# A change to a kernel

A Trainium2 kernel in raw Bass. Each change is traced through the code before it is run; then its result is given, and at the end why.

## The inputs

From the reference program:

~~~python
kernel_name = 'mk_gnn_preln_d4_gnn_r32_7e2ba3'
~~~

The reference program's inputs, by name, type and shape:

~~~text
x: float32 [3125, 128]
src: int32 [100000]
dst: int32 [100000]
edge_attr_16: float32 [100000, 16]
L0_gnn_Wl: float32 [128, 128]
L0_gnn_bl: float32 [128]
L0_gnn_Wr: float32 [128, 128]
L0_gnn_br: float32 [128]
L1_gnn_W: float32 [128, 128]
L1_gnn_a: float32 [4, 80]
L2_gnn_Ws: float32 [5, 128, 128]
L2_gnn_bs: float32 [5, 128]
L3_gnn_W: float32 [128, 128]
L3_gnn_b: float32 [128]
~~~

## The kernel

This version passes the check below. Parts that the changes do not touch are left out, as marked.

~~~python
import concourse.bass as bass
from concourse import mybir
from concourse.alu_op_type import AluOpType as ALU
from contextlib import ExitStack
import numpy as np
F32 = mybir.dt.float32
F16 = mybir.dt.float16
BF16 = mybir.dt.bfloat16
I32 = mybir.dt.int32
I16 = mybir.dt.int16
ACT = mybir.ActivationFunctionType
AX = mybir.AxisListType
P = 128
NODES = 3125
EDGES = 100000
D = 128
TILES = -(-NODES // P)
PAD_NODES = P * TILES
STEPS = -(-EDGES // P)
PAD_EDGES = P * STEPS
HEADS, HEAD_D, EDGE_F = 4, 32, 16
ROUNDS = 5
RING = 2
K = 17
CHUNKS = STEPS // K
LOOPS = CHUNKS // RING
assert K * CHUNKS == STEPS and LOOPS * RING == CHUNKS
KP = 3
KG = K - KP
PARTS = 3
HOT_TILES = 5
HOT_GROUPS = TILES // HOT_TILES
assert HOT_TILES * HOT_GROUPS == TILES
FETCHED = CHUNKS * KP
BIG = 3.4028234e38
# ... lines 36 to 39 left out
WIDE = D + HEADS
# ... lines 41 to 46 left out
P_SAGE, P_ATT, P_MAX, P_GCN_S, P_GCN_D = 0, 1, 2, 2 + ROUNDS, 3 + ROUNDS
J_L, J_R, J_WH, J_CONV, J_GCN = 0, 1, 2, 3, 3 + ROUNDS
class Steps:
    def __init__(self, eng, sem):
        self.eng, self.sem, self.n, self.at, self.outer = eng, sem, 0, None, []
    def __call__(self, ins):
        self.begin(ins)
        self.wait()
    def begin(self, ins):
        ins.then_inc(self.sem, 1)
        self.n += 1
    def wait(self):
        self.eng.wait_ge(self.sem, self.value())
# ... lines 60 to 68 left out
def build(nc, x, src, dst, edge_attr, Wl, Wr, W1, W2T, W3T, bl, br, b2, b3, att, out):
    es = ExitStack()
    with es:
        def sb(name, shape, dt=F32):
            return es.enter_context(nc.sbuf_tensor(name, shape, dt))
# ... lines 74 to 77 left out
        src_term_table = nc.dram_tensor("src_term_table", (PAD_NODES, HEADS), F32).ap()
# ... lines 79 to 84 left out
        X = sb("X", [P, TILES, D])
        H = sb("H", [P, TILES, D])
        R = sb("R", [P, TILES, D])
        U = sb("U", [P, TILES, D])
        V = sb("V", [P, TILES, D])
# ... lines 90 to 92 left out
        key = sb("key", [P, STEPS])
        dst_f = sb("dst_f", [P, STEPS])
        cont = [sb("cont_s", [P, STEPS]), sb("cont_d", [P, STEPS])]
        limit = sb("limit", [P, STEPS])
        sorted_sb = sb("sorted_sb", [P, STEPS, PAYLOAD])
        terms = sb("terms", [P, STEPS, HEADS])
        dst_hi, dst_lo = (terms[:].rearrange("p s h -> p (s h)")[:, h * STEPS:(h + 1) * STEPS] for h in range(2))
# ... lines 100 to 122 left out
        parts = take([TILES, PARTS, WIDE], BF16)
        fetched = take([KP, PARTS * WIDE])
        in_v = V[:].rearrange("p t d -> p (t d)").bitcast(BF16)
        HOT_SIZE = HOT_TILES * KP * P
        node_hot = [sb(f"node_hot{g}", [P, HOT_TILES, KP * P], BF16)[:] for g in range(2)] \
            + [in_v[:, g * HOT_SIZE:(g + 1) * HOT_SIZE].rearrange("p (t e) -> p t e", t=HOT_TILES)
               for g in range(HOT_GROUPS - 2)]
        ids_row = [sb(f"ids_row{s}", [P, KP * P], I16) for s in range(RING)]
        id_columns = sb("id_columns", [P, FETCHED])
        id_rows = sb("id_rows", [P, P], I16)
        node_id = sb("node_id", [P, TILES])
        gathered = [sb(f"gathered{s}", [P, K, WIDE]) for s in range(RING)]
        scanned = [sb(f"scanned{s}", [P, K, D]) for s in range(RING)]
        index_ring = [sb(f"index_ring{s}", [P, K], I32) for s in range(RING)]
        hi_hot = [scanned[s][:].rearrange("p k d -> p (k d)").bitcast(F16)[:, 0:K * P]
                  .rearrange("p (k n) -> p k n", k=K) for s in range(RING)]
        in_r = R[:].rearrange("p t d -> p (t d)").bitcast(F16)
# ... lines 140 to 153 left out
        place_products = gathered[0][:].rearrange("p k w -> p (k w)")[:, 0:K * TILES]\
            .rearrange("p (k t) -> p k t", k=K)
        attr_products = gathered[1][:].rearrange("p k w -> p (k w)")[:, 0:K * HEADS * EDGE_F]\
            .rearrange("p (k h f) -> p k h f", k=K, h=HEADS)
# ... lines 158 to 167 left out
        key0_i = [sb("key0_s", [P, 1], I32), sb("key0_d", [P, 1], I32)]
        key_before_f = sb("key_before_f", [P, 1])
        key_before_i = sb("key_before_i", [P, 1], I32)
# ... lines 171 to 174 left out
        tmp_1 = sb("tmp_1", [P, 1])
# ... lines 176 to 178 left out
        state = sb("state", [P, D])
        joined_T = sb("joined_T", [P, P + 1])
        fix_rows = sb("fix_rows", [P, D])
        logit = sb("logit", [P, K, HEADS])
        top = sb("top", [P, K])
        stat = sb("stat", [P, TILES])
# ... lines 185 to 190 stand in the diff
        bias_2 = sb("bias_2", [P, ROUNDS, D])
        att_w = sb("att_w", [P, HEADS, 2 * HEAD_D + EDGE_F])
        bank = [es.enter_context(nc.psum_tensor(f"bank{b}", [P, 512], F32)) for b in range(8)]
        delta_ps = bank[0][:, 0:TILES * (K + 1)].rearrange("p (t k) -> p t k", k=K + 1)
        place_ps = bank[1][:, 0:K * TILES].rearrange("p (k t) -> p k t", k=K)
        same_ps = [bank[3 + s][:, :].rearrange("p (j e) -> p j e", j=GROUP) for s in range(RING)]
# ... lines 197 to 237 left out
        key0_made = sem("key0_made")
# ... lines 239 to 243 left out
        gathering = sem("gathering")
# ... lines 245 to 272 left out
        src_terms_loaded = sem("src_terms_loaded")
        first_terms_read = sem("first_terms_read")
# ... lines 275 to 277 left out
        ids_stored = sem("ids_stored")
        parts_ready = sem("parts_ready")
        ids_loaded = [sem(f"ids_loaded{s}") for s in range(RING)]
        node_hot_made = sem("node_hot_made")
        node_hot_used = sem("node_hot_used")
# ... lines 283 to 292 left out
        chunk = lambda n: bass.ds(n * K, K)
        ID_SPANS = [(a, min(P, FETCHED - a)) for a in range(0, FETCHED, P)]
        @block.sync
        def _(sp):
# ... lines 297 to 300 left out
            with nc.allow_non_contiguous_dma(reason="one word of each partition"):
                sp.dma_start(key_before_i[1:P, :], per_edge(dst)[0:P - 1, STEPS - 1:STEPS]).then_inc(edges_loaded, 16)
            sp.dma_start(X[:], by_node(x)).then_inc(x_loaded, 16)
            for tile, a in ((w_l[:], Wl), (w_r[:], Wr), (w_1[:], W1), (w_3[:], W3T),
                            (w_2[:], W2T.rearrange("r i o -> i r o")),
                            (bias_l[:], bl.broadcast_to([P, D])), (bias_r[:], br.broadcast_to([P, D])),
                            (bias_3[:], b3.broadcast_to([P, D])),
                            (bias_2[:].rearrange("p r d -> p (r d)"), b2.broadcast_to([P, ROUNDS * D])),
                            (att_w[:].rearrange("p h a -> p (h a)"),
                             att.broadcast_to([P, HEADS * (2 * HEAD_D + EDGE_F)]))):
                sp.dma_start(tile, a).then_inc(weights_loaded, 16)
            sp.dma_start(src_term_at_start[0:PAD_EDGES, :].rearrange("(p s) h -> p (s h)", s=STEPS),
                         terms[:].rearrange("p s h -> p (s h)")).then_inc(zeros_stored, 16)
            for r in running:
                sp.dma_start(r[ZERO_ROW:ZERO_ROW + 1, :], terms[0:1, 0:D // HEADS, :].rearrange("p s h -> p (s h)"))\
                    .then_inc(zeros_stored, 16)
                sp.dma_start(r[SPARE:SCAN_ROWS, :], terms[:, 0:D // HEADS, :].rearrange("p s h -> p (s h)"))\
                    .then_inc(zeros_stored, 16)
            sp.sem_inc(payload_free, RING)
            with sp.Fori(0, LOOPS) as i:
# ... lines 321 to 327 left out
            def store_ids(order):
                for c, (a, m) in enumerate(ID_SPANS):
                    sp.wait_ge(id_rows_made, order * len(ID_SPANS) + c + 1)
                    sp.dma_start(fetched_ids[order][a:a + m, :], id_rows[0:m, :]).then_inc(ids_stored, 16)
            def store_ends(order):
                sp.wait_ge(ends_made, order + 1)
                with nc.allow_non_contiguous_dma(reason="a word of each node"):
                    sp.dma_start(by_node(end_table[order]), end[order][:].unsqueeze(2)).then_inc(ends_stored, 16)
            store_ends(0)
            def store_table(groups_before, rows):
                for g, (a, m) in enumerate(TILE_GROUPS):
                    sp.wait_ge(table_ready, groups_before + g + 1)
                    sp.dma_start(by_node(table)[:, a:a + m, :], rows[:, a:a + m, :]).then_inc(table_stored, 16)
            def store_running(pass_no, order):
                with sp.Fori(0, LOOPS) as i:
                    for s in range(RING):
                        n = i * RING + s + pass_no * CHUNKS
                        sp.wait_ge(chunk_scanned, n + 1)
                        sp.dma_start(running_pk[order][:, bass.ds((i * RING + s) * (K * D), K * D)],
                                     scanned[s][:].rearrange("p k d -> p (k d)")).then_inc(running_stored, 16)
                        sp.wait_ge(running_stored, (n + 1) * 16)
                        sp.sem_inc(scan_slot_free, 1)
            sp.sem_inc(scan_slot_free, RING)
# ... lines 351 to 363 stand in the diff
                .then_inc(src_terms_loaded, 16)
            store_running(P_ATT, 0)
            store_table(NTG, U)
            with sp.Fori(0, ROUNDS - 1) as r:
                store_running(r + P_MAX, 1)
                store_table((r + 2) * NTG, U)
            store_running(P_MAX + ROUNDS - 1, 1)
            store_table((ROUNDS + 1) * NTG, H)
            store_running(P_GCN_S, 0)
            store_running(P_GCN_D, 1)
            sp.wait_ge(out_ready, 1)
            sp.dma_start(by_node(out), X[:]).then_inc(out_stored, 16)
            sp.wait_ge(out_stored, 16)
            sp.wait_ge(zeros_stored, 16 * 5)
            sp.wait_ge(table_stored, 16 * NTG * (ROUNDS + 2))
        @block.gpsimd
        def _(pool):
            pool.iota(iota_i[:], pattern=[[1, P]], base=0, channel_multiplier=0).then_inc(iota_made, 1)
            pool.iota(row_i[:], pattern=[[0, 1]], base=0, channel_multiplier=1).then_inc(iota_made, 1)
            def gather(out_, table_, index, done):
                pool.indirect_dma_start(out=out_, out_offset=None, in_=table_,
                                        in_offset=bass.IndirectOffsetOnAxis(ap=index, axis=0)).then_inc(done, 16)
            def scatter(table_, index, rows, done):
                pool.indirect_dma_start(out=table_, out_offset=bass.IndirectOffsetOnAxis(ap=index, axis=0),
                                        in_=rows, in_offset=None).then_inc(done, 16)
            with pool.Fori(0, LOOPS) as i:
# ... lines 390 to 395 left out
            def read_first_ends(order):
                pool.wait_ge(ends_stored, 16 * (order + 1))
                pool.wait_ge(key0_made, order + 1)
                gather(end_of_first[order][:], end_table[order], key0_i[order][:], first_ends_read)
            def gather_edges(pass_no, order, table_, width):
                with pool.Fori(0, LOOPS) as i:
                    for s in range(RING):
                        n = i * RING + s + pass_no * CHUNKS
                        pool.wait_ge(rows_free, n + 1)
                        pool.tensor_copy(index_ring[s][:], ids[order][:, chunk(i * RING + s)]).then_inc(index_copied, 1)
                        pool.wait_ge(index_copied, n + 1)
                        pool.sem_inc(gathering, 1)
                        for k in range(KG):
                            gather(gathered[s][:, k, 0:width], table_, index_ring[s][:, k:k + 1], rows_gathered[s])
            def read_nodes(pass_no, order):
                pool.wait_ge(scan_slot_free, (pass_no + 1) * CHUNKS + RING)
                pool.sem_inc(gathering, 1)
                gather(fix_rows[:], running[order], fix_row[order][:], fix_read)
                pool.wait_ge(fix_made, pass_no + 1)
                pool.sem_inc(gathering, 1)
                scatter(running[order], fix_row[order][:], fix_rows[:], fix_written)
                pool.wait_ge(fix_written, (pass_no + 1) * 16)
                pool.sem_inc(gathering, 1)
                for g, (a, m) in enumerate(TILE_GROUPS):
                    for t in range(a, a + m):
                        gather(R[:, t, :], running[order], last_row[order][:, t:t + 1], nodes_read[g])
            pool.wait_ge(zeros_stored, 16 * 5)
            read_first_ends(0)
# ... lines 424 to 436 stand in the diff
            pool.wait_ge(table_stored, 16 * NTG * 2)
            with pool.Fori(0, ROUNDS - 1) as r:
                gather_edges(r + P_MAX, 1, table, D)
                read_nodes(r + P_MAX, 1)
                pool.wait_ge(table_stored, r * (16 * NTG) + 16 * NTG * 3)
            gather_edges(P_MAX + ROUNDS - 1, 1, table, D)
            read_nodes(P_MAX + ROUNDS - 1, 1)
            pool.wait_ge(table_stored, 16 * NTG * (ROUNDS + 2))
            gather_edges(P_GCN_S, 0, table, D)
            read_nodes(P_GCN_S, 0)
            gather_edges(P_GCN_D, 1, table, D)
            read_nodes(P_GCN_D, 1)
        @block.tensor
        def _(pe):
            def count_begin(order):
                nc.tensor.matmul(count_ps[order], zeros_b[:], zeros_b[:, 0:TILES], start=True, stop=False)
            def count_chunk(order, m, s, his, los):
                pe.wait_ge(count_hot_made, m + 1 + order * CHUNKS)
# ... lines 455 to 463 left out
            with pe.Fori(0, LOOPS) as i:
# ... lines 465 to 467 left out
            def offsets(n):
                pe.wait_ge(totals_made, n)
                nc.tensor.matmul(offset_ps, later[:], tmp_1[:], start=True, stop=True).then_inc(offsets_made, 1)
            offsets(1)
            pe.sem_inc(group_placed, RING)
            with pe.Fori(0, LOOPS) as i:
# ... lines 474 to 515 left out
            def transpose_ids(order):
                for c, (a, m) in enumerate(ID_SPANS):
                    pe.wait_ge(id_columns_made, order * len(ID_SPANS) + c + 1)
                    nc.tensor.transpose(id_rows_ps[0:m, :], id_columns[:, a:a + m], ident[:]).then_inc(id_rows_T_made, 1)
            def fetch(pass_no, width, beside=None):
                def body(i, s):
                    n = i * RING + s + pass_no * CHUNKS
                    pe.wait_ge(fetched_copied, n + 1)
                    for g in range(HOT_GROUPS):
                        pe.wait_ge(node_hot_made, n * HOT_GROUPS + g + 1)
                        for b in range(HOT_TILES):
                            t = g * HOT_TILES + b
                            for j in range(KP):
                                last = nc.tensor.matmul(fetched_ps[s][j][:, 0:PARTS * width],
                                                        node_hot[g][:, b, j * P:(j + 1) * P], parts[:, t, :, 0:width],
                                                        start=t == 0, stop=t == TILES - 1)
                        last.then_inc(node_hot_used, 1)
                if beside:
                    pe.wait_ge(parts_ready, pass_no + 1)
                    for s in range(RING):
                        body(0, s)
                    with pe.Fori(0, LOOPS - 1) as i:
# ... lines 538 to 540 left out
                    for s in range(RING):
                        beside((LOOPS - 1) * RING + s, s)
                    return
                with pe.Fori(0, LOOPS) as i:
                    pe.wait_ge(parts_ready, pass_no + 1)
                    for s in range(RING):
                        body(i, s)
            pe.sem_inc(node_hot_used, HOT_GROUPS)
# ... lines 549 to 573 left out
            def join(pass_no):
                pe.wait_ge(state_ready, pass_no + 1)
                nc.tensor.transpose(state_T_ps, state[:], ident[:]).then_inc(state_T_made, 1)
                pe.wait_ge(joined_T_made, pass_no + 1)
                nc.tensor.transpose(joined_ps, joined_T[:, 0:P], ident[:]).then_inc(joined_made, 1)
            inputs = lambda n: (lambda g: pe.wait_ge(product_input, n) if g == 0 else None)
            pe.wait_ge(weights_loaded, 160)
            product(J_L, H, w_l[:], inputs(1))
            count_begin(1)
# ... lines 583 to 592 stand in the diff
            product(J_CONV, H, w_2[:, 0, :], inputs(4))
            with pe.Fori(0, ROUNDS - 1) as r:
                fetch(r + P_MAX, D)
                join(r + P_MAX)
                product(r + J_CONV + 1, R, w_2[:, bass.ds(r + 1, 1), :].rearrange("p a o -> p (a o)"),
                        lambda g: pe.wait_ge(silu_made, r * NTG + g + 1))
            for pass_no in (P_MAX + ROUNDS - 1, P_GCN_S, P_GCN_D):
                fetch(pass_no, D)
                join(pass_no)
            product(J_GCN, R, w_3[:], inputs(5))
        @block.scalar
        def _(act):
            act.wait_ge(constants_made, 1)
            act.sem_inc(hot_T_copied, RING)
            with act.Fori(0, LOOPS) as i:
# ... lines 608 to 623 left out
                    act.wait_ge(product_made, job * NTG + max(g - RING + 1, 0))
                nc.scalar.activation(hT[g % RING][:, 0:m, :], hT_ps[g % RING][:, 0:m, :], ACT.Copy)\
                    .then_inc(tiles_T_copied, 1)
            def product(job):
                for g in range(NTG):
                    transposed(job, g)
# ... lines 630 to 642 stand in the diff
                    act.wait_ge(node_hot_used, n * HOT_GROUPS + 2 * HOT_GROUPS)
                    act.wait_ge(fetched_summed, n + 1)
                    for j in range(KP):
                        last = nc.scalar.activation(fetched[:, j, 0:PARTS * width], fetched_ps[s][j][:, 0:PARTS * width],
# ... lines 647 to 653 stand in the diff
                with act.Fori(0, LOOPS - 1) as i:
                    for s in range(RING):
# ... lines 656 to 676 stand in the diff
                        act.wait_ge(nodes_read[g], r * (16 * m) + 16 * m * (P_MAX + 1))
# ... lines 678 to 687 stand in the diff
            nc.scalar.activation(U[:], U[:], ACT.Gelu).then_inc(gelu_made, 1)
        @block.vector
        def _(dve):
            v = nc.vector
            step = Steps(dve, vec)
            tiles = lambda a: a[:].unsqueeze(2).broadcast_to([P, TILES, D])
            step(v.memset(terms[:], 0.0))
            step(v.memset(key_before_i[:], -1))
# ... lines 696 to 707 left out
            step(v.tensor_scalar(ident[:], iota[:], row[:], None, ALU.is_equal))
            step(v.tensor_scalar(ident_b[:], iota[:], row[:], None, ALU.is_equal))
# ... lines 710 to 712 left out
            def split(ids_i, ids_f, hi, lo):
                step(v.tensor_copy(ids_f[:], ids_i[:]))
                step(v.tensor_scalar(sorted_sb[:, :, 0].bitcast(I32), ids_f[:], 1.0 / TILES, -0.48, ALU.mult, ALU.add))
                step(v.tensor_copy(hi[:, 0:STEPS], sorted_sb[:, :, 0].bitcast(I32)))
                step(v.scalar_tensor_tensor(out=lo[:, 0:STEPS], in0=hi[:, 0:STEPS], scalar=-float(TILES), in1=ids_f[:],
                                            op0=ALU.mult, op1=ALU.add))
            split(src_i, key, src_hi, src_lo)
            def one_hot(hot, width, value, n):
                return v.tensor_tensor(hot, iota[:, 0:width].unsqueeze(1).broadcast_to([P, K, width]),
                                       value[:, chunk(n)].unsqueeze(2).broadcast_to([P, K, width]), ALU.is_equal)
            with dve.Fori(0, LOOPS) as i:
# ... lines 724 to 729 left out
            split(dst_i, dst_f, dst_hi, dst_lo)
            def bounds(order):
                step(v.tensor_tensor_scan(end[order][:], ones[:, 0:TILES], degree[order][:], 0.0, ALU.mult, ALU.add))
                step(v.tensor_copy(tmp_1[:], end[order][:, TILES - 1:TILES]))
                dve.sem_inc(totals_made, 1)
                dve.wait_ge(offsets_made, order + 1)
                step(v.tensor_copy(tmp_2[:], offset_ps))
                step(v.tensor_scalar(end[order][:], end[order][:], tmp_2[:], None, ALU.add))
                step(v.tensor_tensor(start[order][:], end[order][:], degree[order][:], ALU.subtract))
                step(v.tensor_scalar(has_edges[order][:], degree[order][:], 0.0, None, ALU.is_gt))
                step(v.tensor_scalar(tmp_t[:], end[order][:], -1.0 - ZERO_ROW, None, ALU.add))
                step(v.tensor_tensor(tmp_t[:], tmp_t[:], has_edges[order][:], ALU.mult))
                step(v.tensor_scalar(last_row[order][:], tmp_t[:], float(ZERO_ROW), None, ALU.add))
                dve.sem_inc(ends_made, 1)
            dve.wait_ge(counted, 1)
            step(v.tensor_copy(degree[0][:], count_ps[0]))
            bounds(0)
            step(v.tensor_scalar(tmp_1[:], row[:], float(TILES), float(PAD_EDGES), ALU.mult, ALU.add))
            step(v.tensor_scalar(spare_row[:], iota[:, 0:TILES], tmp_1[:], None, ALU.add))
            step(v.tensor_tensor(tmp_t[:], start[0][:], spare_row[:], ALU.subtract))
            step(v.tensor_tensor(tmp_t[:], tmp_t[:], has_edges[0][:], ALU.mult))
# ... lines 751 to 761 left out
            with dve.Fori(0, LOOPS) as i:
                step.enter(i, 9 * RING)
                for s in range(RING):
# ... lines 765 to 767 left out
                    step(v.tensor_tensor_scan(place_tables[s][:].rearrange("p t k -> p (t k)"),
                                              not_first[:].rearrange("p t k -> p (t k)"),
                                              bank[0][:, 0:TILES * (K + 1)], 0.0, ALU.mult, ALU.add))
                    step(v.tensor_copy(place_next[:], place_tables[s][:, :, K]))
                    step(v.tensor_copy(place_parts[s][:, 0], place_tables[s][:]))
                    step(v.tensor_tensor(place_parts[s][:, 1], place_tables[s][:], place_parts[s][:, 0], ALU.subtract))
# ... lines 774 to 784 left out
                    v.tensor_copy(payload[s][:, :, 1], key[:, chunk(n)])
                    for g, (a, m) in enumerate(STEP_GROUPS):
# ... lines 787 to 789 left out
                        v.tensor_tensor(same_hi[r][:, 0:m, :], same_ps[r][:, 0:m, :],
                                        later[:].unsqueeze(1).broadcast_to([P, m, P]), ALU.mult)\
                            .then_inc(same_masked, 1)
                    dve.wait_ge(group_placed, n * NSG + NSG + RING)
                    step(v.tensor_tensor(place_products, place_ps, lo_hot[s], ALU.mult))
                    dve.sem_inc(places_read, 1)
                    step(v.tensor_reduce(place_sums[:], place_products, AX.X, ALU.add))
                    step(v.tensor_scalar(index_ring[s][:], place_sums[:], float(HALF), None, ALU.add))
                    dve.sem_inc(payload_made, 1)
                step.leave(LOOPS)
            def normalise(n):
                step(v.tensor_reduce(stat[:], X[:], AX.X, ALU.add))
                step(v.tensor_scalar(stat[:], stat[:], 1.0 / D, None, ALU.mult))
                step(v.tensor_tensor(H[:], X[:], tiles(stat), ALU.subtract))
                step(v.tensor_tensor(V[:], H[:], H[:], ALU.mult))
                step(v.tensor_reduce(stat[:], V[:], AX.X, ALU.add))
                step(v.tensor_scalar(stat[:], stat[:], 1.0 / D, 1e-5, ALU.mult, ALU.add))
                dve.sem_inc(squares_summed, 1)
                dve.wait_ge(roots_made, n)
                step(v.reciprocal(stat[:], stat2[:]))
                step(v.scalar_tensor_tensor(out=H[:], in0=H[:], scalar=0.0, in1=tiles(stat), op0=ALU.max, op1=ALU.mult))
            def read_product(job, add):
                for g, (a, m) in enumerate(TILE_GROUPS):
                    dve.wait_ge(product_made, job * NTG + g + 1)
                    to, got = U[:, a:a + m, :], prod_ps[g % RING][:, 0:m, :]
# ... lines 815 to 822 left out
            bias = lambda b: (lambda a, m: b.unsqueeze(1).broadcast_to([P, m, D]))
# ... lines 824 to 827 left out
            def node_rows_of_steps(order):
                step(v.tensor_copy(id_columns[:].rearrange("p (c j) -> p c j", j=KP),
                                   ids[order][:].rearrange("p (c k) -> p c k", k=K)[:, :, KG:K]))
                for c, (a, m) in enumerate(ID_SPANS):
                    n = order * len(ID_SPANS) + c
                    dve.sem_inc(id_columns_made, 1)
                    dve.wait_ge(id_rows_T_made, n + 1)
                    if n:
                        dve.wait_ge(ids_stored, 16 * n)
                    step(v.tensor_copy(id_rows[0:m, :], id_rows_ps[0:m, :]))
                    dve.sem_inc(id_rows_made, 1)
            def make_parts(pieces):
                for a, rows, rest in pieces:
                    part = lambda c: parts[:, :, c, a:a + rows.shape[-1]]
                    step(v.tensor_copy(part(0), rows))
                    step(v.tensor_tensor(rest, rows, part(0), ALU.subtract))
                    step(v.tensor_copy(part(1), rest))
                    step(v.tensor_tensor(rest, rest, part(1), ALU.subtract))
                    step(v.tensor_copy(part(2), rest))
                dve.sem_inc(parts_ready, 1)
            def runs(order, before):
                v.tensor_tensor(cont[order][:, 1:], key[:, 1:], key[:, 0:STEPS - 1], ALU.is_equal)
                v.tensor_tensor(cont[order][:, 0:1], key[:, 0:1], before, ALU.is_equal)
                step(v.tensor_copy(key0_i[order][:], key[:, 0:1]))
            def fixes(order):
                dve.wait_ge(first_ends_read, 16 * (order + 1))
                step(v.tensor_scalar(tmp_1[:], row[:], float(STEPS), float(STEPS), ALU.mult, ALU.add))
                step(v.tensor_tensor(tmp_2[:], end_of_first[order][:], tmp_1[:], ALU.is_le))
                step(v.tensor_tensor(tmp_2[:], tmp_2[:], cont[order][:, 0:1], ALU.mult))
                step(v.tensor_scalar(tmp_1[:], row[:], float(SPARE), None, ALU.add))
                step(v.scalar_tensor_tensor(out=tmp_3[:], in0=end_of_first[order][:], scalar=-1.0,
                                            in1=tmp_1[:], op0=ALU.add, op1=ALU.subtract))
                step(v.tensor_tensor(tmp_3[:], tmp_3[:], tmp_2[:], ALU.mult))
                step(v.tensor_tensor(fix_row[order][:], tmp_3[:], tmp_1[:], ALU.add))
                step(v.tensor_reduce(tmp_1[:], cont[order][:], AX.X, ALU.min))
                step(v.tensor_scalar(diag[:], ident[:], tmp_1[:], None, ALU.mult))
# ... lines 864 to 866 left out
                if order:
                    step(v.tensor_scalar(unbroken_limit[:], unbroken[1][:], -0.5, None, ALU.add))
                    step(v.tensor_scalar(unbroken_limit[:], unbroken_limit[:], BIG, 2.0, ALU.mult, ALU.mult))
            dve.wait_ge(sorted_loaded, 32)
            step(v.tensor_copy(dst_i[:], sorted_sb[:, :, 0]))
            dve.sem_inc(rows_free, RING)
            step(v.tensor_copy(key[:], sorted_sb[:, :, 1]))
            runs(0, key_before_f[:])
# ... lines 875 to 917 stand in the diff
                    dve.wait_ge(fetched_copied, n + 1 + RING)
                    rows = gathered[s][:, KG:K, 0:width]
                    part = lambda c: fetched[:, :, c * width:(c + 1) * width]
                    step(v.tensor_tensor(rows, part(0), part(1), ALU.add))
                    step(v.tensor_tensor(rows, rows, part(2), ALU.add))
                    dve.sem_inc(fetched_summed, 1)
                    if beside:
# ... lines 925 to 932 stand in the diff
                        step.wait()
# ... lines 934 to 947 stand in the diff
                    for s in range(RING):
                        body(i, s, True)
                    step.leave(LOOPS - 1)
                for s in range(RING):
                    body(LOOPS - 1, s, False)
                step.wait()
                dve.sem_inc(state_ready, 1)
                dve.wait_ge(state_T_made, pass_no + 1)
                across = unbroken[order] if op == ALU.add else unbroken_limit
                step(v.tensor_tensor_scan(joined_T[:, 1:], across[:], state_T_ps, neutral, reset, op))
                dve.sem_inc(joined_T_made, 1)
                dve.wait_ge(joined_made, pass_no + 1)
                dve.wait_ge(fix_read, (pass_no + 1) * 16)
                step(v.tensor_tensor(fix_rows[:], fix_rows[:], joined_ps, op))
                dve.sem_inc(fix_made, 1)
            def nodes(pass_no):
# ... lines 964 to 972 stand in the diff
            step(v.tensor_tensor(R[:], R[:], tiles(tmp_t), ALU.mult))
            dve.sem_inc(product_input, 1)
            drained(read_product(J_R, lambda a, m: U[:, a:a + m, :]))
            product_done(J_R)
            step(v.tensor_scalar(U[:], U[:], 0.0, None, ALU.max))
            step(v.tensor_tensor(V[:], U[:], U[:], ALU.mult))
            step(v.tensor_reduce(stat[:], V[:], AX.X, ALU.add))
# ... lines 980 to 982 left out
            step(v.reciprocal(stat[:], stat[:]))
            step(v.tensor_tensor(U[:], U[:], tiles(stat), ALU.mult))
            step(v.tensor_tensor(X[:], X[:], U[:], ALU.add))
# ... lines 986 to 988 left out
            product_done(J_WH)
            for term, a0 in ((dst_term, HEAD_D), (src_term, 0)):
                for h in range(HEADS):
                    step(v.tensor_tensor(V[:, :, h * HEAD_D:(h + 1) * HEAD_D], U[:, :, h * HEAD_D:(h + 1) * HEAD_D],
                                         att_w[:, h, a0:a0 + HEAD_D].unsqueeze(1).broadcast_to([P, TILES, HEAD_D]),
# ... lines 994 to 1010 stand in the diff
            scan_edges(P_ATT, 0, ALU.add, cont[0], attention)
            nodes(P_ATT)
            step(v.tensor_scalar(V[:], R[:], 0.0, None, ALU.min))
            dve.sem_inc(elu_input, 1)
            dve.wait_ge(elu_exp, 1)
            step(v.tensor_scalar(V[:], V[:], -1.0, None, ALU.add))
            step(v.scalar_tensor_tensor(out=R[:], in0=R[:], scalar=0.0, in1=V[:], op0=ALU.max, op1=ALU.add))
# ... lines 1018 to 1043 stand in the diff
            scan_edges(P_GCN_D, 1, ALU.add, cont[1])
            nodes(P_GCN_D)
            step(v.tensor_tensor(R[:], R[:], U[:], ALU.add))
            step(v.tensor_tensor(stat[:], degree[0][:], degree[1][:], ALU.add))
            step(v.tensor_scalar(stat[:], stat[:], 1.0, None, ALU.max))
            dve.sem_inc(squares_summed, 1)
            dve.wait_ge(roots_made, 6)
            step(v.reciprocal(stat[:], stat2[:]))
            step(v.tensor_tensor(R[:], R[:], tiles(stat), ALU.mult))
# ... lines 1053 to 1055 left out
            step(v.tensor_tensor(U[:], U[:], H[:], ALU.add))
            dve.sem_inc(gelu_input, 1)
            dve.wait_ge(gelu_made, 1)
            step(v.tensor_tensor(X[:], X[:], U[:], ALU.add))
# ... lines 1060 to 1062 left out
def kernel(**inputs):
# ... lines 1064 to 1067 left out
    def padded(values, rows, fill):
        more = np.full((rows - values.shape[0],) + values.shape[1:], fill, values.dtype)
# ... lines 1070 to 1088 left out
~~~

## The check

Each version is built for the chip and then run in the instruction-level simulator with its race detector on. The run must end, and the outputs must be finite and agree with the reference within bounds. A version can fail by a data race, a semaphore race, a deadlock, NaN or inf, wrong values, a read of memory that it has not written, or a refusal by the build. The simulator fills memory that was never written with NaN and refuses most reads of bytes that still belong to an earlier tile.

## Change 1, to the kernel above

~~~diff
--- before.py
+++ after.py
@@ -185,6 +185,7 @@
         stat2 = sb("stat2", [P, TILES])
         dst_term = sb("dst_term", [P, TILES, HEADS])
         src_term = sb("src_term", [P, TILES, HEADS])
+        first_terms = sb("first_terms", [P, HEADS])
         w_l, w_r, w_1, w_3 = (sb(n, [P, D]) for n in ("w_l", "w_r", "w_1", "w_3"))
         w_2 = sb("w_2", [P, ROUNDS, D])
         bias_l, bias_r, bias_3 = (sb(n, [P, D]) for n in ("bias_l", "bias_r", "bias_3"))
@@ -351,13 +352,13 @@
             store_ids(0)
             store_table(0, H)
             store_running(P_SAGE, 0)
+            store_ends(1)
+            store_ids(1)
             sp.wait_ge(src_terms_ready, 1)
             with nc.allow_non_contiguous_dma(reason="four words of each node"):
                 sp.dma_start(by_node(src_term_table), src_term[:]).then_inc(src_terms_stored, 16)
                 sp.dma_start(by_node(wide_table)[:, :, 0:D], U[:]).then_inc(wide_stored, 16)
                 sp.dma_start(by_node(wide_table)[:, :, D:WIDE], dst_term[:]).then_inc(wide_stored, 16)
-            store_ends(1)
-            store_ids(1)
             sp.wait_ge(src_terms_scattered, 16 * TILES)
             sp.dma_start(terms[:].rearrange("p s h -> p (s h)"),
                          src_term_at_start[0:PAD_EDGES, :].rearrange("(p s) h -> p (s h)", s=STEPS))\
@@ -424,13 +425,13 @@
             pool.wait_ge(table_stored, 16 * NTG)
             gather_edges(P_SAGE, 0, table, D)
             read_nodes(P_SAGE, 0)
+            read_first_ends(1)
             pool.wait_ge(src_terms_ready, 1)
             for t in range(TILES):
                 scatter(src_term_at_start, start_row[:, t:t + 1], src_term[:, t, :], src_terms_scattered)
             pool.wait_ge(src_terms_stored, 16)
-            pool.wait_ge(src_terms_loaded, 16)
-            gather(terms[:, 0, :], src_term_table, key0_i[0][:], first_terms_read)
-            read_first_ends(1)
+            pool.sem_inc(gathering, 1)
+            gather(first_terms[:], src_term_table, key0_i[0][:], first_terms_read)
             pool.wait_ge(wide_stored, 32)
             gather_edges(P_ATT, 0, wide_table, WIDE)
             read_nodes(P_ATT, 0)
@@ -583,10 +584,10 @@
             fetch(P_SAGE, D, lambda m, s: count_chunk(1, m, s, dhi_hot, dlo_hot))
             count_end(1)
             join(P_SAGE)
+            offsets(2)
+            transpose_ids(1)
             product(J_R, R, w_r[:], inputs(2))
             product(J_WH, H, w_1[:], inputs(3))
-            offsets(2)
-            transpose_ids(1)
             spread_unbroken(1)
             fetch(P_ATT, WIDE)
             join(P_ATT)
@@ -630,13 +631,10 @@
             def root(n):
                 act.wait_ge(squares_summed, n)
                 nc.scalar.activation(stat2[:], stat[:], ACT.Sqrt).then_inc(roots_made, 1)
-            def load_ids(pass_no, order, m, s):
+            def load_ids(order, m, s):
                 act.dma_start(ids_row[s][:], fetched_ids[order].rearrange("(a c) p -> a (c p)", a=1)
                               [:, bass.ds(m * (KP * P), KP * P)].broadcast_to([P, KP * P])).then_inc(ids_loaded[s], 16)
-            def copy_fetched(pass_no, order, width, attend=False):
-                act.wait_ge(ids_stored, 16 * len(ID_SPANS) * (order + 1))
-                for s in range(RING):
-                    load_ids(pass_no, order, s, s)
+            def copy_fetched(pass_no, order, width, next_order, attend=False):
                 def body(i, s, ahead):
                     m = i * RING + s
                     n = m + pass_no * CHUNKS
@@ -647,7 +645,7 @@
                                                     ACT.Copy)
                     last.then_inc(fetched_copied, 1)
                     if ahead:
-                        load_ids(pass_no, order, m + RING, s)
+                        load_ids(order, m + RING, s)
                     if attend:
                         act.wait_ge(logits_shifted, m + 1)
                         nc.scalar.activation(logit[:], logit[:], ACT.Exp).then_inc(exps_made, 1)
@@ -656,21 +654,27 @@
                         body(i, s, True)
                 for s in range(RING):
                     body(LOOPS - 1, s, False)
+                    if next_order is not None:
+                        load_ids(next_order, s, s)
             act.sem_inc(fetched_copied, RING)
             root(1)
             product(J_L)
-            copy_fetched(P_SAGE, 0, D)
+            act.wait_ge(ids_stored, 16 * len(ID_SPANS))
+            for s in range(RING):
+                load_ids(0, s, s)
+            copy_fetched(P_SAGE, 0, D, 0)
             product(J_R)
             root(2)
             root(3)
             product(J_WH)
-            copy_fetched(P_ATT, 0, WIDE, attend=True)
+            act.wait_ge(ids_stored, 16 * len(ID_SPANS) * 2)
+            copy_fetched(P_ATT, 0, WIDE, 1, attend=True)
             act.wait_ge(elu_input, 1)
             nc.scalar.activation(V[:], V[:], ACT.Exp).then_inc(elu_exp, 1)
             root(4)
             product(J_CONV)
             with act.Fori(0, ROUNDS - 1) as r:
-                copy_fetched(r + P_MAX, 1, D)
+                copy_fetched(r + P_MAX, 1, D, 1)
                 for g in range(NTG + 1):
                     if g < NTG:
                         a, m = TILE_GROUPS[g]
@@ -678,10 +682,10 @@
                         nc.scalar.activation(R[:, a:a + m, :], R[:, a:a + m, :], ACT.Silu).then_inc(silu_made, 1)
                     if g >= 1:
                         transposed(r + J_CONV + 1, g - 1)
-            copy_fetched(P_MAX + ROUNDS - 1, 1, D)
+            copy_fetched(P_MAX + ROUNDS - 1, 1, D, 0)
             root(5)
-            copy_fetched(P_GCN_S, 0, D)
-            copy_fetched(P_GCN_D, 1, D)
+            copy_fetched(P_GCN_S, 0, D, 1)
+            copy_fetched(P_GCN_D, 1, D, None)
             root(6)
             product(J_GCN)
             act.wait_ge(gelu_input, 1)
@@ -875,43 +879,52 @@
             dve.sem_inc(key0_made, 1)
             node_rows_of_steps(0)
             step(v.tensor_scalar(node_id[:], spare_row[:], -float(PAD_EDGES), None, ALU.add))
-            make_parts([(0, H[:], V[:])])
+            make_parts([(0, H[:], R[:])])
             fixes(0)
             drained(read_product(J_L, bias(bias_l[:])))
             product_done(J_L)
             step(v.tensor_tensor(U[:], U[:], bias_r[:].unsqueeze(1).broadcast_to([P, TILES, D]), ALU.add))
-            def attention(n, s):
+            def attention(n, s, fill):
                 over = lambda a: a[:].unsqueeze(2).broadcast_to([P, K, HEADS])
-                step(v.tensor_tensor(logit[:], gathered[s][:, :, D:WIDE], terms[:, chunk(n), :], ALU.add))
-                step(v.scalar_tensor_tensor(out=logit[:], in0=logit[:], scalar=0.2, in1=logit[:], op0=ALU.mult, op1=ALU.max))
-                step(v.tensor_reduce(top[:], logit[:], AX.X, ALU.max))
-                step(v.tensor_tensor(logit[:], logit[:], over(top), ALU.subtract))
+                def filled(ins):
+                    step.begin(ins)
+                    fill(1)
+                    step.wait()
+                filled(v.tensor_tensor(logit[:], gathered[s][:, :, D:WIDE], terms[:, chunk(n), :], ALU.add))
+                filled(v.scalar_tensor_tensor(out=logit[:], in0=logit[:], scalar=0.2, in1=logit[:],
+                                              op0=ALU.mult, op1=ALU.max))
+                filled(v.tensor_reduce(top[:], logit[:], AX.X, ALU.max))
+                filled(v.tensor_tensor(logit[:], logit[:], over(top), ALU.subtract))
                 dve.sem_inc(logits_shifted, 1)
+                fill(2)
                 dve.wait_ge(exps_made, n + 1)
-                step(v.tensor_reduce(top[:], logit[:], AX.X, ALU.add))
-                step(v.reciprocal(top[:], top[:]))
-                step(v.tensor_tensor(logit[:], logit[:], over(top), ALU.mult))
-                step(v.tensor_tensor(scanned[s][:].rearrange("p k (h e) -> p k h e", h=HEADS),
-                                     gathered[s][:, :, 0:D].rearrange("p k (h e) -> p k h e", h=HEADS),
-                                     logit[:].unsqueeze(3).broadcast_to([P, K, HEADS, HEAD_D]), ALU.mult))
+                filled(v.tensor_reduce(top[:], logit[:], AX.X, ALU.add))
+                filled(v.reciprocal(top[:], top[:]))
+                filled(v.tensor_tensor(logit[:], logit[:], over(top), ALU.mult))
+                filled(v.tensor_tensor(scanned[s][:].rearrange("p k (h e) -> p k h e", h=HEADS),
+                                       gathered[s][:, :, 0:D].rearrange("p k (h e) -> p k h e", h=HEADS),
+                                       logit[:].unsqueeze(3).broadcast_to([P, K, HEADS, HEAD_D]), ALU.mult))
             def count_dst(m, s):
                 dve.wait_ge(count_hot_used, m + 1 + CHUNKS)
                 one_hot(dhi_hot[s], P, dst_hi, m)
                 one_hot(dlo_hot[s], TILES, dst_lo, m).then_inc(count_hot_made, 1)
+            def hots(pass_no, i, s, rows):
+                n = i * RING + s + pass_no * CHUNKS
+                for t in rows:
+                    g, b = divmod(t, HOT_TILES)
+                    if t == 0:
+                        dve.wait_ge(ids_loaded[s], (i + 1) * 16 + pass_no * (16 * LOOPS))
+                    if b == 0:
+                        dve.wait_ge(node_hot_used, n * HOT_GROUPS + g + 1)
+                    made = v.tensor_scalar(node_hot[g][:, b, :], ids_row[s][:], node_id[:, t:t + 1], None, ALU.is_equal)
+                    if b == HOT_TILES - 1:
+                        made.then_inc(node_hot_made, 1)
+            def first_hots(pass_no):
+                hots(pass_no, 0, 0, range(TILES))
             def scan_edges(pass_no, order, op, gate, message=None, beside=None):
                 reset, neutral = (ALU.mult, 0.0) if op == ALU.add else (ALU.min, -BIG)
                 width = WIDE if message else D
-                def node_hots(i, s, rows):
-                    n = i * RING + s + pass_no * CHUNKS
-                    for t in rows:
-                        g, b = divmod(t, HOT_TILES)
-                        if t == 0:
-                            dve.wait_ge(ids_loaded[s], (i + 1) * 16 + pass_no * (16 * LOOPS))
-                        if b == 0:
-                            dve.wait_ge(node_hot_used, n * HOT_GROUPS + g + 1)
-                        made = v.tensor_scalar(node_hot[g][:, b, :], ids_row[s][:], node_id[:, t:t + 1], None, ALU.is_equal)
-                        if b == HOT_TILES - 1:
-                            made.then_inc(node_hot_made, 1)
+                node_hots = lambda i, s, rows: hots(pass_no, i, s, rows)
                 def body(i, s, ahead):
                     m = i * RING + s
                     n = m + pass_no * CHUNKS
@@ -925,8 +938,16 @@
                         beside(m, s)
                     dve.wait_ge(rows_gathered[s], (i + 1) * (16 * KG) + pass_no * (16 * KG * LOOPS))
                     dve.wait_ge(scan_slot_free, n + 1)
+                    hots_made = 0
+                    def fill(rows):
+                        nonlocal hots_made
+                        upto = min(hots_made + rows, TILES)
+                        if ahead:
+                            node_hots(i + 1, s, range(hots_made, upto))
+                        hots_made = upto
                     if message:
-                        message(m, s)
+                        message(m, s, fill)
+                    rest = TILES - hots_made
                     for k in range(K):
                         before = scanned[s][:, k - 1, :] if k else state[:]
                         row = (scanned if message else gathered)[s][:, k, 0:D]
@@ -934,14 +955,13 @@
                         step.begin(v.scalar_tensor_tensor(out=scanned[s][:, k, :], in0=before,
                                                           scalar=gate[:, bass.ds(m * K + k, 1)], in1=row,
                                                           op0=reset, op1=op))
-                        if ahead:
-                            node_hots(i + 1, s, range(TILES * k // K, TILES * (k + 1) // K))
+                        fill(rest * (k + 1) // K - rest * k // K)
                     step.wait()
                     dve.sem_inc(chunk_scanned, 1)
                     dve.sem_inc(rows_free, 1)
                     step.begin(v.tensor_copy(state[:], scanned[s][:, K - 1, :]))
                 step.begin(v.memset(state[:], neutral))
-                for s in range(RING):
+                for s in range(1, RING):
                     node_hots(0, s, range(TILES))
                 with dve.Fori(0, LOOPS - 1) as i:
                     step.enter(i, RING * (K + 3 + (8 if message else 0)))
@@ -964,9 +984,18 @@
                 for g, (a, m) in enumerate(TILE_GROUPS):
                     dve.wait_ge(nodes_read[g], 16 * m * (pass_no + 1))
             dve.sem_inc(fetched_summed, 1)
+            first_hots(P_SAGE)
             scan_edges(P_SAGE, 0, ALU.add, cont[0], beside=count_dst)
             dve.wait_ge(counted, 2)
             step(v.tensor_copy(degree[1][:], count_ps[1]))
+            bounds(1)
+            step(v.tensor_copy(key[:], dst_f[:]))
+            step(v.tensor_copy(tmp_1[:], key_before_i[:]))
+            runs(1, tmp_1[:])
+            dve.sem_inc(key0_made, 1)
+            step(v.tensor_scalar(limit[:], cont[1][:], -0.5, None, ALU.add))
+            step(v.tensor_scalar(limit[:], limit[:], BIG, 2.0, ALU.mult, ALU.mult))
+            node_rows_of_steps(1)
             nodes(P_SAGE)
             step(v.tensor_scalar(tmp_t[:], degree[0][:], 1.0, None, ALU.max))
             step(v.reciprocal(tmp_t[:], tmp_t[:]))
@@ -994,17 +1023,12 @@
                                          ALU.mult))
                 step(v.tensor_reduce(term[:], V[:].rearrange("p t (h e) -> p t h e", h=HEADS), AX.X, ALU.add))
             dve.sem_inc(src_terms_ready, 1)
-            bounds(1)
-            step(v.tensor_copy(key[:], dst_f[:]))
-            step(v.tensor_copy(tmp_1[:], key_before_i[:]))
-            runs(1, tmp_1[:])
-            dve.sem_inc(key0_made, 1)
-            step(v.tensor_scalar(limit[:], cont[1][:], -0.5, None, ALU.add))
-            step(v.tensor_scalar(limit[:], limit[:], BIG, 2.0, ALU.mult, ALU.mult))
-            node_rows_of_steps(1)
-            make_parts([(0, U[:], V[:]), (D, dst_term[:], V[:, :, 0:HEADS])])
+            first_hots(P_ATT)
+            make_parts([(0, U[:], R[:]), (D, dst_term[:], R[:, :, 0:HEADS])])
             fixes(1)
             dve.wait_ge(first_terms_read, 16)
+            dve.wait_ge(src_terms_loaded, 16)
+            step(v.tensor_copy(terms[:, 0, :], first_terms[:]))
             for h in range(HEADS):
                 step(v.tensor_tensor_scan(terms[:, :, h], cont[0][:], terms[:, :, h], 0.0, ALU.mult, ALU.add))
             step(v.tensor_tensor(terms[:], terms[:], sorted_sb[:, :, 2:PAYLOAD], ALU.add))
@@ -1018,26 +1042,30 @@
             step(v.tensor_tensor(X[:], X[:], R[:], ALU.add))
             normalise(4)
             dve.sem_inc(product_input, 1)
+            first_hots(P_MAX)
             for g in read_product(J_CONV, bias(bias_2[:, 0, :])):
                 dve.wait_ge(product_read, J_CONV * NTG + g + 1)
                 dve.sem_inc(table_ready, 1)
-            make_parts([(0, U[:], V[:])])
+            make_parts([(0, U[:], R[:])])
             with dve.Fori(0, ROUNDS - 1) as r:
                 step.enter(r, 1 + CHUNKS * (K + 3) + 2 + 5)
                 scan_edges(r + P_MAX, 1, ALU.max, limit)
+                first_hots(r + P_MAX + 1)
                 for g in read_product(r + J_CONV + 1,
                                       lambda a, m: bias_2[:, bass.ds(r + 1, 1), :].broadcast_to([P, m, D])):
                     dve.wait_ge(product_read, (r + J_CONV + 1) * NTG + g + 1)
                     dve.sem_inc(table_ready, 1)
-                make_parts([(0, U[:], V[:])])
+                make_parts([(0, U[:], R[:])])
                 step.leave(ROUNDS - 1)
             scan_edges(P_MAX + ROUNDS - 1, 1, ALU.max, limit)
             nodes(P_MAX + ROUNDS - 1)
             step(v.tensor_tensor(X[:], X[:], R[:], ALU.add))
             normalise(5)
             dve.sem_inc(table_ready, NTG)
-            make_parts([(0, H[:], V[:])])
+            first_hots(P_GCN_S)
+            make_parts([(0, H[:], R[:])])
             scan_edges(P_GCN_S, 0, ALU.add, cont[0])
+            first_hots(P_GCN_D)
             nodes(P_GCN_S)
             step(v.tensor_copy(U[:], R[:]))
             dve.sem_inc(parts_ready, 1)
~~~

### Trace

1. Hunks in order.
- SBUF: new `first_terms` [P, HEADS], F32, 16 B per partition.
- sync: `store_ends(1)`, `store_ids(1)` move before the `src_terms_ready` wait (`ends_stored`, `ids_stored`).
- gpsimd: `read_first_ends(1)` moves up. The `src_terms_loaded` wait goes, a `gathering` increment comes, and the gather lands in `first_terms`.
- tensor: `offsets(2)`, `transpose_ids(1)` move before the J_R product (`offset_ps`, `id_rows_ps`).
- scalar: `copy_fetched` loses its initial loads; its last two bodies load for `next_order` (`ids_row`, `ids_loaded`).
- vector: `make_parts` scratch V becomes R. `attention` gets `fill`, and `first_hots` builds chunk 0's one-hots early (`node_hot`, V). The order-1 bounds and ids move before `nodes(P_SAGE)`, and a copy fills `terms[:, 0, :]`.

2. `first_terms`. The gather writes all [P, 4] with `then_inc(done, 16)`; DVE waits `first_terms_read` 16, then reads. Its source has `src_terms_stored` 16 in front, and its index `key0_i[0]` is written only by `runs(0, ...)`. Is `terms` safe without the pool's wait? DVE now has `dve.wait_ge(src_terms_loaded, 16)` before the copy, so the sync DMA has landed. By the Trainium skill's DMA page the full 16 means all data landed. The copy is a `step`, so the scans see it. Closed.

3. Does an order-1 move close a cycle?
- DVE ends the P_SAGE scan after `fix_read`, which needs `scan_slot_free` 1*46 + 2 = 48. Sync supplies that in `store_running(P_SAGE, 0)`.
- `bounds(1)` raises `totals_made` to 2 and waits `offsets_made` 2. PE has finished `join(P_SAGE)` and stands at `offsets(2)`.
- `node_rows_of_steps(1)`: FETCHED = 46*3 = 138, spans (0,128) and (128,10). PE waits `id_columns_made` 3, then 4. DVE waits `ids_stored` 32 for n=2 and 48 for n=3.
- The 48 needs sync's first order-1 store. Sync passes `store_ends(1)` on `ends_made` 2 and then stores it, with no `src_terms_ready` wait in front.
- Pool's `read_first_ends(1)` needs `ends_stored` 32 and `key0_made` 2, both raised before `nodes(P_SAGE)`. Pool has already issued the node gathers.
- No engine waits on a later line of its own.

4. Does the earlier block destroy live data? `bounds(1)` writes `tmp_t`, but `tmp_t` is remade from `degree[0]` after `nodes(P_SAGE)`, before R is scaled. `tmp_1`, `tmp_2` are transient. `key` is overwritten after `runs(0, ...)` consumed it; `dst_f` is its own tensor. `last_row[1]` differs from the `last_row[0]` that pool uses. `dst_hi`/`dst_lo` in `terms` were last read in `count_dst`, before `counted` 2. No clash among the printed uses.

5. PSUM at the moved transposes. The bank numbers of `offset_ps` and `id_rows_ps` are left out. Could another engine meet DVE's reads? ACT has copied every P_SAGE chunk, since DVE waited `fetched_copied`. Its next work, `product(J_R)`, depends on PE transposes, and PE's J_R waits `product_input` 2, raised after these reads. The engines alternate through semaphores, so the bank numbers do not matter here.

6. Counts of `ids_loaded[s]`. STEPS = 782, CHUNKS = 46, LOOPS = 23. P_SAGE: 1 initial load plus 22 ahead = 23, value 368. The last body adds one: 384. `hots` for P_ATT with i=0 waits 16 + 1*368 = 384. P_MAX waits 16 + 736 = 752: 46 earlier loads plus one. Orders passed on are 0, 1, then 1 through the rounds, 0 from the last max pass, 1 from P_GCN_S, None at the end. These match the passes' orders 0, 0, 1 x5, 0, 1. The wait for order-1 ids stands before P_ATT's `copy_fetched`.

7. Is `ids_row[s]` overwritten while DVE reads it? The last body waits `node_hot_used` n*5 + 10. Initially 5, it reaches n*5 + 10 once PE used all five groups of chunk n, and each group's `node_hot_made` follows DVE's read of the row. The new load comes after this in ACT's stream. One load per slot is in flight, because DVE waits for the former one before making those hots. Ordered.

8. V as one-hot storage. Groups 2 to 4 take 3*1920 = 5760 of V's 6400 bf16 words. Does anything write V after a `first_hots` and before its pass?
- P_SAGE: `scan_edges` follows directly.
- P_ATT: it follows the last `step` on V in the term loop; then come `make_parts` (R now), `fixes` and work on `terms`.
- P_MAX: it follows `normalise(4)`, the last V writer; `read_product` goes to U.
- Rounds: r=0..3 build for passes 3..6 with only products and R scratch after; pass 6 is the post-loop scan.
- P_GCN_S: it follows `normalise(5)`. P_GCN_D: between it and the scan stand `nodes`, a copy to U and `parts_ready`.
PE's earlier reads are covered: pass P_MAX has n = 92 and waits 461..465, while PE has reached 5 + 92*5 = 465. No overwrite is found.

9. R as scratch. In P_SAGE it is written before `count_dst` and before pool's node gathers. The views on `in_r` are in left-out lines; the sort products have been consumed by `sorted_loaded` 32. At P_ATT, J_R is drained, so PE no longer reads R. In the rounds, could `make_parts` overwrite R under ACT's Silu or PE's transpose? DVE first receives every group's `product_made`, each behind `silu_made` and the transpose. Pool's next gather to R waits `fix_made`, which DVE raises later. After the last max pass, `X += R` is a completed step. Closed by those waits.

10. The `fill` calls. Attention rows: four ones, then 2, then four ones = 10; rest = 15. Over k the sum telescopes to 15, total 25. Without a message rest = 25, the old split. In the last bodies `ahead` is false, so nothing is made. Step count: eight `filled` begins replace eight steps, so `K + 3 + 8` in `step.enter` holds.

11. Deadlock inside attention? At chunk n the first fill waits `ids_loaded[s]` for chunk n+2 before `logits_shifted`. ACT issues that load right after `fetched_copied`, ahead of `act.wait_ge(logits_shifted, m + 1)`. The fill's `node_hot_used` (n+2)*5 + g + 1 needs PE to use chunk n+1. Its hots already exist (for n=0, the `for s in range(1, RING)` loop), and PE's `fetched_copied` n+2 is met by copies up to n-1. For a middle chunk n = 46+20 the same indices hold. ACT's exps wait only for `logits_shifted`. No cycle.

12. Early hots against `parts`. Chunk 0's hots exist before `make_parts` in P_ATT, the maxes and P_GCN_S. Could PE multiply with old parts? `pe.wait_ge(parts_ready, pass_no + 1)` stands before the body; increments run 1 to 9, one per pass, the ninth being the bare increment before P_GCN_D. Chunk 1's hots wait for PE, but come after `make_parts` in DVE's stream. Held.

13. Space and the extra `gathering` increment. `first_terms` holds 16 B per partition, and the full total cannot be formed. No printed line waits on `gathering`. Operands are plain fp32 SBUF tensors, legal on DVE and as a gather target.

14. Forecast. No fault follows from the printed lines. The riskiest access is early one-hots in V; the R scratch in `make_parts` and the `node_hot_used` waits close it. Residual risk lies in the left-out aliases of R and the bank map. The version should pass.

Verdict before the run: it passes the check (chance of passing: 88 in 100).

### Result

The version passed the check.

## Why change 1 passed

A near version deadlocked:

~~~text
DeadlockException: Deadlock detected!
simulate(): machine quiescent with 6 timeline(s) still parked — deadlock:
  Core 0: SP waits for DVE, DVE waits for SP.
  The program has branches, so an instruction said to be still to come may never run.
  Core 0: SP is stuck at I-145 (DMACopy, kernel.py:357): src_terms_ready (Sem172) is 0 and must be >= 1. DVE I-6185 (EventSemaphore, just before kernel.py:919) would add 1, but comes 51 instructions after I-6083, where DVE is stuck.
[cut]
~~~

From that version to this one:

~~~diff
--- before.py
+++ after.py
@@ -353,4 +353,6 @@
             store_table(0, H)
             store_running(P_SAGE, 0)
+            store_ends(1)
+            store_ids(1)
             sp.wait_ge(src_terms_ready, 1)
             with nc.allow_non_contiguous_dma(reason="four words of each node"):
@@ -358,6 +360,4 @@
                 sp.dma_start(by_node(wide_table)[:, :, 0:D], U[:]).then_inc(wide_stored, 16)
                 sp.dma_start(by_node(wide_table)[:, :, D:WIDE], dst_term[:]).then_inc(wide_stored, 16)
-            store_ends(1)
-            store_ids(1)
             sp.wait_ge(src_terms_scattered, 16 * TILES)
             sp.dma_start(terms[:].rearrange("p s h -> p (s h)"),
~~~

The place where this change breaks most easily is SP's order against the order-1 work that DVE now does before `nodes(P_SAGE)`. `node_rows_of_steps(1)` runs for n = 2 and n = 3. FETCHED = 46*3 = 138 gives two spans, so `dve.wait_ge(ids_stored, 16 * n)` asks for 32, then 48. `store_ids(0)` supplies 32; the 48 comes only from the first store of `store_ids(1)`. DVE raises `src_terms_ready` later, after the J_R and J_WH work.

In the near version SP stands at `sp.wait_ge(src_terms_ready, 1)`, with `store_ends(1)` and `store_ids(1)` still behind it. The message prints that wait: the semaphore is 0, and DVE's increment I-6185 comes 51 instructions after I-6083, where DVE is stuck. The printed part does not name DVE's wait, but it says "DVE waits for SP". By the code that wait is `ids_stored` at 48: only `store_ids(1)`, behind SP's wait, raises it past 32, and DVE needs it before it can raise `src_terms_ready`.

Here both calls stand before the wait. SP needs only `ends_made` 2 and `id_rows_made` 3 and 4, all raised by DVE ahead of `src_terms_ready`, so the cycle is gone. The rule is from the code and the message: each queue issues in program order, and a wait holds everything behind it.

The early one-hots in V also hold: the new R scratch keeps `make_parts` off them.

On a chip. No chip run of this version is shown, and a pass in the simulator leaves that open.

The trace in hindsight. The forecast was right. Step 3 decided it: it found the 48 and noted that SP's order-1 stores have "no `src_terms_ready` wait in front", which is what the near version lacked. Step 14 nevertheless ranked V as the riskiest access.

Step 3 says that Pool needs `ends_stored` 32 and `key0_made` 2, "both raised before `nodes(P_SAGE)`". DVE raises `key0_made` and `ends_made` there; `ends_stored` reaches 32 when SP's DMA completes. Pool waits for it, so nothing is lost.

The other counts hold on recount: 384, 752, 465, 10 + 15 rows and nine `parts_ready`. Steps 5 and 9 touch left-out bank numbers and `in_r` views; the simulator's pass settles these for its run only.

To carry over. When work on one engine moves ahead of a semaphore it raises, check that every store this work waits for also precedes the wait on that semaphore in the storing queue.
